# A change to a kernel

A Trainium2 kernel in Tile for eight cores. Each change is traced through the code before it is run; then its result is given, and at the end why.

## The inputs

From the reference program:

~~~python
kernel_name = 'mk_conv_attn_hybrid_d2_conv_nchw512_r2_37b21f'
~~~

The reference program's inputs, by name, type and shape, before any split over the cores:

~~~text
x: bfloat16 [16, 256, 32, 32]
L0_conv_Wq: bfloat16 [32, 256]
L0_conv_bq: bfloat16 [32]
L0_conv_Wk: bfloat16 [32, 256]
L0_conv_bk: bfloat16 [32]
L0_conv_Wv: bfloat16 [32, 256]
L0_conv_bv: bfloat16 [32]
L0_conv_Wo: bfloat16 [256, 32]
L0_conv_bo: bfloat16 [256]
L0_conv_gamma: bfloat16 [1]
L1_attn_K1_w: bfloat16 [256, 256]
L1_attn_K1_b: bfloat16 [256]
L1_attn_Q1_w: bfloat16 [256, 256]
L1_attn_K2_w: bfloat16 [256, 256]
L1_attn_K2_b: bfloat16 [256]
L1_attn_Q2_w: bfloat16 [256, 256]
L1_attn_V_w: bfloat16 [256, 256]
L1_attn_lambda_q1: bfloat16 [8, 1]
L1_attn_lambda_k1: bfloat16 [8, 1]
L1_attn_lambda_q2: bfloat16 [8, 1]
L1_attn_lambda_k2: bfloat16 [8, 1]
L1_attn_gn_w: bfloat16 [256]
L1_attn_gn_b: bfloat16 [256]
L1_attn_out_w: bfloat16 [256, 256]
L1_attn_out_b: bfloat16 [256]
L1_ffn_router: bfloat16 [256, 8]
L1_ffn_shared_gate: bfloat16 [256, 128]
L1_ffn_shared_up: bfloat16 [256, 128]
L1_ffn_shared_down: bfloat16 [128, 256]
L1_ffn_W_gate: bfloat16 [8, 256, 128]
L1_ffn_W_up: bfloat16 [8, 256, 128]
L1_ffn_W_down: bfloat16 [8, 128, 256]
~~~

## The kernel

This version passes the check below. Parts that the changes do not touch are left out, as marked.

~~~python
import concourse.bass as bass
from concourse import mybir
from concourse.kernels.custom_comms.operand import get_peer_info
from concourse.libnrt import PhysicalAddress
from concourse.replica_groups import logical_to_physical_core_id
BF = mybir.dt.bfloat16
F32 = mybir.dt.float32
I32 = mybir.dt.int32
AF = mybir.ActivationFunctionType
ALU = mybir.AluOpType
AX = mybir.AxisListType
NB = 2
C = 256
N = 1024
H = 8
E = 8
SCALE = 1.0 / (32.0 ** 0.5)
SAFE_SCORE = 60.0
QUIET = 4
def input_shard_spec():
    return {"x": (("core_a", "core_b", "hbm"), None, None, None)}
def kernel(tc, ins, outs):
    nc = tc.nc
    out = outs[0]
    V, S, G, T, D = nc.vector, nc.scalar, nc.gpsimd, nc.tensor, nc.sync
    from contextlib import ExitStack
    with ExitStack() as ctx:
        ctx.enter_context(nc.allow_low_precision(reason="bf16 activations"))
        W = ctx.enter_context(tc.tile_pool(name="w", bufs=1))
        A1 = ctx.enter_context(tc.tile_pool(name="act1", bufs=1))
        A2 = ctx.enter_context(tc.tile_pool(name="act2", bufs=2))
        P = ctx.enter_context(tc.tile_pool(name="ps", bufs=1, space=bass.MemoryType.PSUM))
        ET = mybir.EngineType
        with tc.manual_schedule(engines={ET.PE, ET.Activation, ET.DVE, ET.Pool}):
            body(tc, nc, ins, out, W, A1, A2, P, V, S, G, T, D)
def body(tc, nc, ins, out, W, A1, A2, P, V, S, G, T, D):
    cnt = [0]
    def nm(s):
        cnt[0] += 1
        return f"{s}{cnt[0]}"
    def wt(shape, dt=BF, name="w"):
        n = nm(name)
        return W.tile(shape, dt, name=n, tag=n)
    def psS():
        return P.tile([128, 1024], F32, name=nm("pS"), tag="S", bufs=3)
    fl = {"i": 0, "o": None, "hold": None, "tail": None}
    def psF():
        fl["i"] = fl["i"] ^ 1 if fl["o"] is None else fl["o"] ^ 1
        return P.tile([128, 512], F32, name=nm("pF"), tag=f"F{fl['i']}", bufs=1)[:]
    def psO():
        fl["o"] = (fl["i"] if fl["hold"] is None else fl["hold"]) ^ 1
        return P.tile([128, 512], F32, name=nm("pO"), tag=f"F{fl['o']}", bufs=1)
    def psG():
        if fl["tail"] is None:
            return psF()
        fl["tail"] = fl["tail"][1], fl["tail"][0]
        return fl["tail"][0]
    def pieces(ps_fn, start=0, width=512):
        n = 512
        for c in range(0, width, n):
            yield ps_fn()[:, 0:n], slice(start + c, start + c + n)
# ... lines 62 to 72 left out
    def row_bcast(ap, n):
        return ap.rearrange("(o c) -> o c", o=1).to_broadcast([128, n])
# ... lines 75 to 87 left out
    def col2(name):
        t = wt([128, 2])
        D.dma_start(out=t[:], in_=ins[name].rearrange("(m p) -> p m", p=128))
        return t
    wn = {}
    def load_w(n):
        t = A2.tile([128, 2, 256], BF, name="wn" + n, tag="a", bufs=10)
        D.dma_start(out=t[:], in_=ins[f"L1_attn_{n}_w"].rearrange("(m p) c -> p m c", p=128))
        wn[n] = t
# ... lines 97 to 104 left out
    lam_in = wt([128, 4, 8])
    for i, n in enumerate(("q1", "k1", "q2", "k2")):
        D.dma_start(out=lam_in[:, i, :], in_=row_bcast(ins["L1_attn_lambda_" + n].rearrange("a b -> (a b)"), 8))
    xt1 = wt([128, 2, N], name="x")
# ... lines 109 to 114 left out
    wu = wt([128, 9, 2, 128], name="wu")
    wd = wt([128, 9, 256], name="wd")
    for t, nsh, nex in ((wg, "gate", "W_gate"), (wu, "up", "W_up")):
        D.dma_start(out=t[:, 0, :, :], in_=ins["L1_ffn_shared_" + nsh].rearrange("(k p) h -> p k h", p=128))
        D.dma_start(out=t[:, 1:9, :, :].rearrange("p e k h -> p (e k) h"), in_=ins["L1_ffn_" + nex].rearrange("e (k p) h -> p (e k) h", p=128))
    D.dma_start(out=wd[:, 0, :], in_=ins["L1_ffn_shared_down"][:, :])
    D.dma_start(out=wd[:, 1:9, :], in_=ins["L1_ffn_W_down"].rearrange("e h c -> h e c"))
    ident = wt([128, 128], name="ident")
    G.memset(ident[:], 0.0)
# ... lines 124 to 151 left out
    def warm(n):
        if "t" not in wtile:
            wtile["t"] = P.tile([128, 512], F32, name=nm("pW"), tag="F1", bufs=1)
        for _ in range(n):
            T.matmul(wtile["t"][:], cen[:, 0, 0:128], cen[:].rearrange("p k c -> p (k c)"), start=True, stop=True)
    warm(13)
    pt = P.tile([128, 2048], BF, name="ptw", tag="S", bufs=3)
# ... lines 159 to 175 left out
    def prep_wo():
        pt = P.tile([128, 2048], BF, name="ptwo", tag="S", bufs=3)
        for m in range(2):
            T.transpose(pt[0:32, 128 * m:128 * m + 128], wo_n[:, m, :], ident[:])
        V.tensor_copy(woT[:], pt[0:32, 0:256].rearrange("p (m c) -> p m c", m=2))
        V.tensor_copy(wv32[:], wv_ext[:])
        V.tensor_reduce(womean[:], woTf, axis=AX.X, op=ALU.add)
        V.tensor_scalar(womean[:], womean[:], 1.0 / 256, None, ALU.mult)
        V.tensor_scalar(woTc[:], woTf, womean[:, 0:1], None, ALU.subtract)
        V.scalar_tensor_tensor(woTl[:], woTf, womean[:, 0:1], woTc[:], ALU.subtract, ALU.subtract)
# ... lines 186 to 190 left out
    def prep():
        for n in ("Q1", "K1", "V", "Q2", "K2", "out"):
            pt = psF().bitcast(BF) if n == "out" else psS()[:].bitcast(BF)
            for m in range(2):
                for k in range(2):
                    T.transpose(pt[:, 256 * k + 128 * m:256 * k + 128 * m + 128], wn[n][:, m, 128 * k:128 * k + 128], ident[:])
            t = wt([128, 2, 256], name="wT" + n)
            (V.tensor_copy if n == "out" else S.copy)(t[:], pt[:, 0:512].rearrange("p (k c) -> p k c", k=2))
            wT[n] = t
            yield
    def prep_lambda():
        l2 = wt([128, 2, 8], F32)
        lv = lam_in[:].rearrange("p (a b) h -> p a b h", b=2)
        V.tensor_tensor(l2[:], lv[:, :, 0, :], lv[:, :, 1, :], ALU.mult)
        S.activation(l2[:], l2[:], AF.Exp)
        V.tensor_tensor(neglam[:], l2[:, 1, :], l2[:, 0, :], ALU.subtract)
        V.tensor_scalar(neglam[:], neglam[:], -0.2, None, ALU.add)
    def prep_out():
        wom = wt([128, 2], F32)
        V.tensor_reduce(wom[:], wT["out"][:], axis=AX.X, op=ALU.add)
        V.tensor_scalar(wom[:], wom[:], 1.0 / 256, None, ALU.mult)
        for k in range(2):
            V.tensor_scalar(outTc[:, k, :], wT["out"][:, k, :], wom[:, k:k + 1], None, ALU.subtract)
        V.tensor_copy(outb32[:], outb[:])
        V.tensor_copy(gnw32[:], gnw[:])
        V.tensor_copy(outbc[:], center_cols(outb, psF))
        yield 0.0
    def small(shape, dt=F32, name="sm", bufs=4):
        return A2.tile(shape, dt, name=nm(name), tag=name + "_" + "_".join(map(str, shape)) + str(dt), bufs=bufs)
    def center_cols(col, ps_fn):
        ps = ps_fn()
        for m in range(2):
            for k in range(2):
                T.matmul(ps[:, m:m + 1], cen[:, k, 128 * m:128 * m + 128], col[:, k:k + 1], start=(k == 0), stop=(k == 1))
        return ps[:, 0:2]
    def rsqrt(v_in, n, eps, on_pool):
        if eps:
# ... lines 228 to 246 left out
    def tmp4(name):
        return A2.tile([128, 2, N], BF, name=nm(name), tag="tmp4", bufs=4)
    def ln_apply(tcen, dst, ps_fn, out):
        fill = ps_fn is psF
        sq = None if "sq" in out else tmp4("sq")
        def square(hf, m):
            sl = slice(512 * hf, 512 * hf + 512)
            if fill:
                G.tensor_tensor(sq[:, m, sl], tcen[:, m, sl], tcen[:, m, sl], ALU.mult)
            else:
                S.activation(sq[:, m, sl], tcen[:, m, sl], AF.Square)
        def inv_std(hs):
            n = 4 * len(hs)
            ps = ps_fn()
            for j in range(n):
                for k in range(2):
                    c = 512 * hs[0] + 128 * j
                    T.matmul(ps[:, j:j + 1], sq[:, k, c:c + 128], ones_col[:], start=(j == 0 and k == 0), stop=(j == n - 1 and k == 1), skip_group_check=True)
            r = rsqrt(ps[:, 0:n], n, 1e-5, not fill)
            hi = small([128, n], BF, name="rhi")
            V.tensor_copy(hi[:], r)
# ... lines 268 to 270 left out
        def scale(hf, hi, lo, j0):
            for pb, sl in pieces(ps_fn, 512 * hf):
                n = (sl.stop - sl.start) // 128
                for j in range(n):
                    o = pb[:, 128 * j:128 * j + 128]
                    jj = sl.start // 128 - j0 + j
                    T.matmul(o, hi[:, jj:jj + 1].to_broadcast([128, 128]), ident[:], start=True, stop=False, skip_group_check=True)
                    T.matmul(o, lo[:, jj:jj + 1].to_broadcast([128, 128]), ident[:], start=False, stop=True, skip_group_check=True)
                for m in range(2):
                    V.tensor_tensor(dst[:, m, sl], tcen[:, m, sl], pb, ALU.mult)
        if fill and "sq" not in out:
            for hf in range(2):
                for m in range(2):
                    square(hf, m)
            yield 5.4
        if fill or "sq" in out:
# ... lines 287 to 291 left out
            for hf in range(2):
                scale(hf, hi, lo, 0)
                yield 0.4
        else:
            for m in range(2):
                square(0, m)
# ... lines 298 to 309 left out
    def stage_l0(b, ps_fn):
        x = x_sb[b]
        pk = ps_fn()
        for rr in range(4):
            for k in range(2):
                T.matmul(pk[:, 0:256], wkpad[:, k, rr, :], x[:, k, 256 * rr:256 * rr + 256], start=(rr == 0 and k == 0), stop=(rr == 3 and k == 1))
        kt = A2.tile([128, 8, 32], F32, name=nm("kt"), tag="kt")
        V.tensor_scalar(kt[:].rearrange("p j d -> p (j d)"), pk[:, 0:256], bk4[:, 0:1], None, ALU.add)
# ... lines 318 to 323 left out
        qt = A2.tile([128, 8, 32], F32, name=nm("qt"), tag="qt")
# ... lines 325 to 337 left out
        at = small([32, 32], F32, name="l0at")
        V.transpose(at[:], a[:])
        yield 3.5
        m1 = A2.tile([32, 257], BF, name=nm("m1"), tag="m1")
        m1l = A2.tile([32, 256], BF, name=nm("m1l"), tag="m1l")
# ... lines 343 to 350 left out
        wc = A2.tile([128, 2, 256], BF, name=nm("weffc"), tag="weffc", bufs=1)
        wcl = A2.tile([128, 2, 256], BF, name=nm("weffl"), tag="weffl", bufs=1)
        wp = A2.tile([128, 2, 256], BF, name=nm("weff"), tag="weff")
# ... lines 354 to 366 left out
        beff = A2.tile([128, 2], F32, name=nm("beff"), tag="beff")
# ... lines 368 to 374 left out
        tcn = A2.tile([128, 2, N], F32, name=nm("tcen"), tag="tcen")
        st[b].update(beff=beff, tcen=tcn)
        for hf in range(2):
            for m in range(2):
                ms = slice(128 * m, 128 * m + 128)
                for pc, sl in pieces(ps_fn, 512 * hf):
                    fl["hold"] = fl["i"]
                    for wi, w_ in enumerate((wc, wcl)):
                        for k in range(2):
                            T.matmul(pc, w_[:, k, ms], x[:, k, sl], start=(wi == 0 and k == 0), stop=(wi == 1 and k == 1))
                        if wi == 0 and ps_fn is psF:
                            yield 0.0
                    fl["hold"] = None
                    V.tensor_scalar(tcn[:, m, sl], pc, beffc[:, m:m + 1], None, ALU.add)
                    yield 0.0
        for k in range(2):
            ks = slice(128 * k, 128 * k + 128)
            pe = psF()[:, 0:256]
            T.matmul(pe, m1[:, ks], woTf, start=True, stop=False, skip_group_check=True)
            T.matmul(pe[:, ks], ident[:], ident[:], start=False, stop=True, skip_group_check=True)
            V.tensor_copy(wp[:, k, :], pe)
        st[b].update(weff=wp)
        yield 1.4
    def stage_proj(b, ps_fn):
        xn = tmp4("xn")
        qk = {}
        for n in ("Q1", "K1", "Q2", "K2"):
            qk[n] = A2.tile([128, 2, N], BF, name=nm(n), tag="p" + n)
        v = vone[b]
        st[b].update(qk=qk)
        ln = ln_apply(st[b]["tcen"], xn, ps_fn, {})
        order = [("K1", 0, 1), ("Q2", 0, 0), ("K2", 0, 0), ("V", 0), ("V", 1), ("V", 2), ("V", 3), ("K2", 0, 1),
                 ("Q1", 0, 1), ("Q2", 0, 1), ("Q1", 1, 0), ("K1", 1, 0), ("K1", 1, 1), ("Q2", 1, 0), ("K2", 1, 0), ("K2", 1, 1), ("Q1", 1, 1), ("Q2", 1, 1)]
        first = [("Q1", 0, 0), ("K1", 0, 0)]
        if ps_fn is psF:
            yield from ln
            order = first + order
        else:
            next(ln)
            yield
            next(ln)
            for item in first:
                one(b, item, xn, ps_fn)
            yield
            yield from ln
        for item in order:
            one(b, item, xn, psF)
            yield 0.0
    def one(b, item, xn, ps_fn):
        qk, v = st[b]["qk"], vone[b]
        n = item[0]
        if n == "V":
            for jj in range(2):
# ... lines 428 to 431 left out
                V.tensor_copy(v[:, j, :, 0:32], pp.rearrange("p (h d) -> p h d", h=H))
        else:
            _, m, hf = item
            t = qk[n]
            for pp, sl in pieces(ps_fn, 512 * hf):
                for k in range(2):
                    T.matmul(pp, wT[n][:, k, 128 * m:128 * m + 128], xn[:, k, sl], start=(k == 0), stop=(k == 1))
                if ps_fn is not psF:
                    if n[0] == "K":
                        S.activation(t[:, m, sl], pp, AF.Identity, bias=kb32[n][:, m:m + 1])
                    else:
                        S.copy(t[:, m, sl], pp)
                elif n[0] == "K":
                    V.tensor_scalar(t[:, m, sl], pp, kb[n][:, m:m + 1], None, ALU.add)
                else:
                    V.tensor_copy(t[:, m, sl], pp)
        ready.add((b,) + item)
# ... lines 449 to 455 left out
    def stage_bound():
        cols = wt([128, 8], F32, name="bndc")
        for i in range(4):
            n, m = str(i // 2 + 1), i % 2
            ms = slice(128 * m, 128 * m + 128)
            pg = psF()
            for z, w_ in enumerate((wT["Q" + n], wT["K" + n])):
                for k in range(2):
                    T.matmul(pg[:, 128 * z:128 * z + 128], w_[:, k, ms], w_[:, k, ms], start=(k == 0), stop=(k == 1))
            gq = A2.tile([128, 128], F32, name=nm("gq"), tag="gq", bufs=1)
            gk = A2.tile([128, 128], F32, name=nm("gk"), tag="gk", bufs=1)
# ... lines 467 to 486 left out
        yield 3.0
        one = wt([128, 1], F32, name="bndu")
        V.memset(one[:], 1.0)
        pc = psF()
        T.matmul(pc[0:1, 0:1], ok[:], one[:], start=True, stop=True)
        V.tensor_copy(safe[:], pc[0:1, 0:1])
        yield 0.5
    def attn_by_max(b):
        qk, v = st[b]["qk"], vone[b]
        o = A2.tile([128, 8, C], BF, name=nm("o"), tag="o")
        st[b]["o"] = o
        for h in range(H):
            hg, rows = h // 4, slice(32 * (h % 4), 32 * (h % 4) + 32)
            for qt in range(8):
                outs_ = []
                for n in ("1", "2"):
                    ps = psS()
                    for z in range(2):
                        T.matmul(ps[:, 512 * z:512 * z + 512], qk["Q" + n][rows, hg, 128 * qt:128 * qt + 128], qk["K" + n][rows, hg, 512 * z:512 * z + 512], start=True, stop=True)
                    m = small([128, 1], name="smax")
                    V.tensor_reduce(m[:], ps[:], axis=AX.X, op=ALU.max, negate=True)
                    V.tensor_scalar(m[:], m[:], SCALE, None, ALU.mult)
                    a = A2.tile([128, 1024], BF, name=nm("a"), tag="a", bufs=10)
                    S.activation(a[:], ps[:], AF.Exp, scale=SCALE, bias=m[:, 0:1])
                    pt = psF().bitcast(BF)
                    for kt in range(8):
                        T.transpose(pt[:, 128 * kt:128 * kt + 128], a[:, 128 * kt:128 * kt + 128], ident[:])
                    at = A2.tile([128, 1024], BF, name=nm("a"), tag="a", bufs=10)
# ... lines 515 to 523 left out
                    V.tensor_scalar(t[:], po[:, 0:32], r[:, 0:1], None, ALU.mult)
                    outs_.append(t)
                V.tensor_tensor(o[:, qt, 32 * h:32 * h + 32], outs_[0][:], outs_[1][:], ALU.add)
        for hg in range(2):
            for qc in range(4):
                landed[b, hg, qc] = 0.0
    def attn(b):
        qk, v = st[b]["qk"], vone[b]
        o = A2.tile([128, 8, C], BF, name=nm("o"), tag="o")
        st[b]["o"] = o
        units = [(hg, qc, s, kp) for hg in range(2) for qc in range(4) for s in range(2) for kp in range(4)]
        live = {}
        def scores(u):
# ... lines 537 to 539 left out
            yield (b, "K" + n, hg, kp // 2)
            qq, kk = (qk["Q1"], qk["K1"]) if s == 0 else (qk["Q2"], qk["K2"])
            ps = [psS(), psS()]
            for k2 in range(2):
                kt = 2 * kp + k2
                for h in range(4):
                    T.matmul(ps[h // 2][:].rearrange("p (h k q) -> p h k q", h=2, k=2)[:, h % 2, k2, :],
                             kk[32 * h:32 * h + 32, hg, 128 * kt:128 * kt + 128],
                             qq[32 * h:32 * h + 32, hg, 256 * qc:256 * qc + 256], start=True, stop=True)
            aa = []
            for hp in range(2):
                a = A2.tile([128, 2, 2, 256], BF, name=nm("a"), tag="a", bufs=10)
                S.activation(a[:].rearrange("p h k q -> p (h k q)"), ps[hp][:], AF.Exp, scale=SCALE)
                aa.append(a)
            live[u] = aa
        def av(u):
# ... lines 556 to 562 left out
            for h in range(4):
                for k2 in range(2):
                    for qt in range(2):
                        first = kp == 0 and h == 0 and k2 == 0 and qt == 0
                        last = kp == 3 and h == 3 and k2 == 1 and qt == 1
                        T.matmul(pov[:, qt, h, :], aa[h // 2][:, h % 2, k2, 128 * qt:128 * qt + 128], v[:, 2 * kp + k2, 4 * hg + h, :],
                                 start=first, stop=last, skip_group_check=True)
            if kp < 3:
                return
            r = small([128, 2, 4], name="den")
            V.reciprocal(r[:], pov[:, :, :, 32])
            if s == 0:
                live["o1"] = A2.tile([128, 2, 4, 32], F32, name=nm("o1"), tag="o1", bufs=2)
                V.tensor_tensor(live["o1"][:], pov[:, :, :, 0:32], r[:].rearrange("p a (h o) -> p a h o", o=1).to_broadcast([128, 2, 4, 32]), ALU.mult)
            else:
                V.tensor_tensor(r[:], r[:], neglam[:, 4 * hg:4 * hg + 4].rearrange("p (o h) -> p o h", o=1).to_broadcast([128, 2, 4]), ALU.mult)
                o2 = A2.tile([128, 2, 4, 32], F32, name=nm("o2"), tag="o2", bufs=2)
                V.tensor_tensor(o2[:], pov[:, :, :, 0:32], r[:].rearrange("p a (h o) -> p a h o", o=1).to_broadcast([128, 2, 4, 32]), ALU.mult)
                (V if (b, hg, qc) == (1, 1, 3) else G).tensor_tensor(o[:, 2 * qc:2 * qc + 2, 128 * hg:128 * hg + 128],
                                live["o1"][:].rearrange("p a h d -> p a (h d)"), o2[:].rearrange("p a h d -> p a (h d)"), ALU.add)
                landed[b, hg, qc] = clock[0] + 2.8
            fl["o"], fl["i"] = None, fl["o"]
        yield from scores(0)
        n = len(units)
        for u in range(n):
            if u + 1 < n:
                yield from scores(u + 1)
            if u % 4 == 3:
                todo = [u - 3, u - 2]
            elif u % 4 == 0 and u:
                todo = [u - 2, u - 1]
            else:
                todo = []
            yield not todo
# ... lines 597 to 601 left out
    def stage_gn(b, k, ps_fn):
        o = st[b]["o"]
        if k == 0:
            st[b].update(oT=A2.tile([128, 2, N], BF, name=nm("oT"), tag="oT"), wA=A2.tile([128, 2, 256], BF, name=nm("wA"), tag="wA"),
                         wAc=A2.tile([128, 2, 256], BF, name=nm("wAc"), tag="wAc"), bc=A2.tile([128, 2], BF, name=nm("bc"), tag="bc"))
        oT, wA, wAc, bc = (st[b][n] for n in ("oT", "wA", "wAc", "bc"))
        stt = small([128, 4, 6], name="bst")
        for qc in range(4):
# ... lines 610 to 612 left out
            for j in range(2):
                T.transpose(ptv[:, 128 * j:128 * j + 128], o[:, 2 * qc + j, 128 * k:128 * k + 128], ident[:])
            if fl["tail"] is None:
                V.tensor_copy(oT[:, k, 256 * qc:256 * qc + 256], ptv[:, 0:256])
                V.bn_stats(stt[:, qc, :], oT[:, k, 256 * qc:256 * qc + 256])
            else:
                V.bn_stats(stt[:, qc, :], ptv[:, 0:256])
                S.copy(oT[:, k, 256 * qc:256 * qc + 256], ptv[:, 0:256])
# ... lines 621 to 631 left out
        V.scalar_tensor_tensor(var[:], ge[:, 0:1], ge[:, 2:3], ge[:, 1:2], ALU.mult, ALU.add)
        tail = fl["tail"] is not None
        rs = rsqrt(var[:], 1, 0, tail)
        yield 2.4
# ... lines 636 to 641 left out
    def stage_post(b, ps_fn):
# ... lines 643 to 647 left out
        biasc = A2.tile([128, 2], F32, name=nm("biasc"), tag="biasc")
# ... lines 649 to 653 left out
        bias = A2.tile([128, 2], F32, name=nm("bias"), tag="bias")
        V.tensor_tensor(bias[:], outb32[:], pb[:, 0:2], ALU.subtract)
        yield 1.2
        btot = A2.tile([128, 2], F32, name=nm("btot"), tag="btot")
# ... lines 658 to 661 left out
        for hf in range(2):
            for m in range(2):
# ... lines 664 to 667 left out
                sl = slice(512 * hf, 512 * hf + 512)
                (G if m else V).tensor_tensor(info["sq"][:, m, sl], tcn[:, m, sl], tcn[:, m, sl], ALU.mult)
                V.tensor_copy(thi[:, m, sl], tcn[:, m, sl])
                G.tensor_tensor(tlo[:, m, sl], tcn[:, m, sl], thi[:, m, sl], ALU.subtract)
                yield 1.8 if hf and m else 0.0
        xn2 = A2.tile([128, 2, N], BF, name=nm("xn2"), tag="xn2", bufs=1)
        yield from ln_apply(tcn, xn2, ps_fn, info)
        st[b].update(btot=btot, xn2=xn2)
        yield from router(b, ps_fn, thi, tlo, info["r"], False)
    def router(b, ps_fn, thi, tlo, rinv, tail):
# ... lines 678 to 680 left out
        for j in range(8):
            for i_, t_ in enumerate((thi, tlo)):
                for k in range(2):
                    T.matmul(pr[:, 8 * j:8 * j + 8], t_[:, k, 128 * j:128 * j + 128], rout[:, k, :], start=(j == 0 and i_ == 0 and k == 0),
                             stop=(j == 7 and i_ == 1 and k == 1), skip_group_check=True)
            if j == 3 and not tail:
                fl["hold"] = fl["i"]
                yield 0.0
                fl["hold"] = None
        for hf in range(2):
            V.tensor_tensor(lg[:, 4 * hf:4 * hf + 4, :], pr[:, 32 * hf:32 * hf + 32].rearrange("p (j e) -> p j e", e=8),
# ... lines 692 to 700 left out
        if tail:
            th = A2.tile([128, 8, 8], F32, name=nm("rth"), tag="rth", bufs=1)
            S.activation(th[:], ex[:], AF.Tanh, scale=0.5)
        else:
            S.activation(ex[:], ex[:], AF.Exp)
        sel = small([128, 8, 8], name="rsel", bufs=2)
        V.tensor_tensor(sel[:], lg[:], top[:, :, 1:2].to_broadcast([128, 8, 8]), ALU.is_ge)
        yield 1.0
        if tail:
            V.tensor_scalar(ex[:], th[:], -1.0, 1.0, ALU.mult, ALU.add)
            V.reciprocal(ex[:], ex[:])
            yield
            V.scalar_tensor_tensor(ex[:], th[:], 1.0, ex[:], ALU.add, ALU.mult)
        den = small([128, 8], name="rden")
        V.tensor_reduce(den[:], ex[:], axis=AX.X, op=ALU.add)
# ... lines 716 to 721 left out
        cw = A2.tile([128, 8, 8], BF, name=nm("cw"), tag="cw")
# ... lines 723 to 725 left out
    def base_start(b):
        x, oT, wA, wp = (x_sb[b],) + tuple(st[b][k] for k in ("oT", "wA", "weff"))
        st[b]["bps"] = [psS(), psS()]
        for m in range(2):
            for hf in range(2):
                sl = slice(512 * hf, 512 * hf + 512)
                for k in range(2):
                    T.matmul(st[b]["bps"][m][:, sl], wp[:, k, 128 * m:128 * m + 128], x[:, k, sl], start=(k == 0), stop=False, skip_group_check=True)
            yield
        for m in range(2):
            for hf in range(2):
                sl = slice(512 * hf, 512 * hf + 512)
                T.matmul(st[b]["bps"][m][:, sl], wA[:, 0, 128 * m:128 * m + 128], oT[:, 0, sl], start=False, stop=False, skip_group_check=True)
            yield
    def post_tail(b):
# ... lines 741 to 743 left out
        def bias_of(w_, c):
            for m in range(2):
                for k in range(2):
                    T.matmul(pa[:, c + m:c + m + 1], w_[:, k, 128 * m:128 * m + 128], bc[:, k:k + 1], start=(k == 0), stop=(k == 1))
        bias_of(outTc, 0)
        py = {}
        toks = [(0, 256), (256, 256), (512, 512)]
        def cols(t):
            return slice(toks[t][0], toks[t][0] + toks[t][1])
        def proj(t, m):
            py[t, m] = psF()[:, 0:toks[t][1]]
            for k in range(2):
                T.matmul(py[t, m], wAc[:, k, 128 * m:128 * m + 128], oT[:, k, cols(t)], start=(k == 0), stop=(k == 1))
        biasc = A2.tile([128, 2], F32, name=nm("biasc"), tag="biasc")
        V.tensor_tensor(biasc[:], outbc[:], pa[:, 0:2], ALU.subtract)
        sq, thi, tlo = tmp4("sq"), tmp4("thi"), tmp4("tlo")
        xn2 = A2.tile([128, 2, N], BF, name=nm("xn2"), tag="xn2", bufs=1)
        base = [[A2.tile([128, 512], F32, name=nm("base"), tag="a", bufs=10) for hf in range(2)] for m in range(2)]
        def resid(t, m):
            V.scalar_tensor_tensor(tcn[:, m, cols(t)], py[t, m], biasc[:, m:m + 1], tcn[:, m, cols(t)], ALU.add, ALU.add)
            S.activation(sq[:, m, cols(t)], tcn[:, m, cols(t)], AF.Square)
        inv = small([128, 8], name="rinv")
        def inv_std(t, v):
            c, n = toks[t][0], toks[t][1] // 128
            for j in range(n):
                for k in range(2):
                    T.matmul(v[:, j:j + 1], sq[:, k, c + 128 * j:c + 128 * j + 128], ones_col[:], start=(k == 0), stop=(k == 1), skip_group_check=True)
            ve = small([128, n], name="rs")
            V.tensor_scalar(ve[:], v[:, 0:n], 1e-5, None, ALU.add)
            G.tensor_tensor(inv[:, c // 128:c // 128 + n], ve[:], mhalf[:, 0:n], ALU.pow)
        def hilo(t):
            c, n = toks[t][0] // 128, toks[t][1] // 128
            hi = small([128, n], BF, name="rhi")
            V.tensor_copy(hi[:], inv[:, c:c + n])
            lo = small([128, n], BF, name="rlo")
            V.tensor_tensor(lo[:], inv[:, c:c + n], hi[:], ALU.subtract)
            return hi, lo
        def spread(t, hl):
            pb = psF()[:, 0:toks[t][1]]
            for j in range(toks[t][1] // 128):
                for i, w_ in enumerate(hl):
                    T.matmul(pb[:, 128 * j:128 * j + 128], w_[:, j:j + 1].to_broadcast([128, 128]), ident[:], start=(i == 0), stop=(i == 1), skip_group_check=True)
            return pb
        def scale(t, pb):
            for m in range(2):
                V.tensor_tensor(xn2[:, m, cols(t)], tcn[:, m, cols(t)], pb, ALU.mult)
        def base_end(m):
            for hf in range(2):
                sl = slice(512 * hf, 512 * hf + 512)
                T.matmul(bps[m][:, sl], wA[:, 1, 128 * m:128 * m + 128], oT[:, 1, sl], start=False, stop=True, skip_group_check=True)
        def split_hi(hf, m):
            sl = slice(512 * hf, 512 * hf + 512)
            S.copy(thi[:, m, sl], tcn[:, m, sl])
        def split_lo(hf):
            for m in range(2):
                sl = slice(512 * hf, 512 * hf + 512)
                G.tensor_tensor(tlo[:, m, sl], tcn[:, m, sl], thi[:, m, sl], ALU.subtract)
        def base_out(m):
            for hf in range(2):
                S.activation(base[m][hf][:], bps[m][:, 512 * hf:512 * hf + 512], AF.Identity, bias=btot[:, m:m + 1])
        wtile["t"] = pa
        proj(0, 0)
        proj(0, 1)
        resid(0, 0)
        resid(0, 1)
        proj(1, 0)
        base_end(0)
        inv_std(0, pv)
        warm(2)
        proj(1, 1)
        resid(1, 0)
        resid(1, 1)
        bias_of(wT["out"], 2)
        base_end(1)
        hl = hilo(0)
        pb = spread(0, hl)
        bias = A2.tile([128, 2], F32, name=nm("bias"), tag="bias")
        V.tensor_tensor(bias[:], outb32[:], pa[:, 2:4], ALU.subtract)
        btot = A2.tile([128, 2], F32, name=nm("btot"), tag="btot")
        V.tensor_tensor(btot[:], bias[:], st[b]["beff"][:], ALU.add)
        base_out(0)
        base_out(1)
        scale(0, pb)
        proj(2, 0)
        inv_std(1, pv[:, 8:16])
        resid(2, 0)
        def rest():
            split_hi(0, 0)
            split_hi(0, 1)
            split_lo(0)
            proj(2, 1)
            resid(2, 1)
            hl = hilo(1)
            yield
            scale(1, spread(1, hl))
            inv_std(2, psF())
            yield
            split_hi(1, 0)
            hl = hilo(2)
            yield
            scale(2, spread(2, hl))
            split_hi(1, 1)
            split_lo(1)
            yield
        st[b].update(xn2=xn2, base=base, rest=rest(), router=router(b, psF, thi, tlo, [inv[:, 0:4], inv[:, 4:8]], True))
    def ffn_out(b, hf, hh, ps_fn):
        x, oT, wA, wp, btot = (x_sb[b],) + tuple(st[b][k] for k in ("oT", "wA", "weff", "btot"))
        yo = A2.tile([128, 2, 2, 256], BF, name=nm("yo"), tag="yo", bufs=3)
        yout[2 * b + hf] = yo
        for m in range(2):
            ms = slice(128 * m, 128 * m + 128)
            for py, sl in pieces(ps_fn, 512 * hf):
                fl["hold"] = fl["i"]
                for k in range(2):
                    T.matmul(py, wp[:, k, ms], x[:, k, sl], start=(k == 0), stop=False)
                for k in range(2):
                    T.matmul(py, wA[:, k, ms], oT[:, k, sl], start=False, stop=False)
                for e in range(9):
                    T.matmul(py, wd[:, e, ms], hh[:, :, e, :], start=False, stop=(e == 8))
                    if ps_fn is psF and e % 2 == 0 and e < 8:
                        yield 0.0
                fl["hold"] = None
                if fl["tail"] is None:
                    V.tensor_scalar(yo[:, :, m, :], py.rearrange("p (q c) -> p q c", q=2), btot[:, m:m + 1], None, ALU.add)
                else:
                    S.activation(yo[:, :, m, :], py.rearrange("p (q c) -> p q c", q=2), AF.Identity, bias=btot[:, m:m + 1])
                yield 0.0
    def halves(ap):
        return ap.rearrange("p (q c) -> p q c", q=2)
    def bcast_cw(b, ps_fn):
        cw = st[b]["cw"]
        cwT = A2.tile([8, N], BF, name=nm("cwT"), tag="cwT", bufs=1)
        for hf in range(2):
            for pc, sl in pieces(ps_fn, 512 * hf):
                for c in range(sl.start, sl.stop, 128):
                    T.matmul(pc[0:8, c - sl.start:c - sl.start + 128], cw[:, c // 128, :], ident[:], start=True, stop=True)
                V.tensor_copy(cwT[:, sl], pc[0:8, :])
            D.dma_start(out=cwd[b, hf], in_=cwT[:, 512 * hf:512 * hf + 512])
            yield 1.0
    def load_cb(b, hf):
        r = []
        for q in range(2):
            cb = A2.tile([128, 4, 512], BF, name=nm("cb"), tag="tmp4", bufs=4)
            D.dma_start(out=cb[:], in_=cwd[b, hf, 4 * q:4 * q + 4].rearrange("(o e) n -> o e n", o=1).to_broadcast([128, 4, 512]))
            r += [cb[:, e, :] for e in range(4)]
        return r
    def stage_ffn_fill(b, ps_fn, ship):
        xn2 = st[b]["xn2"]
        yield from bcast_cw(b, ps_fn)
        for hf in range(2):
            sl = slice(512 * hf, 512 * hf + 512)
            cb = load_cb(b, hf)
            hh = A2.tile([128, 2, 9, 256], BF, name=nm("hh"), tag="hh", bufs=1)
            for e in range(9):
                g = A2.tile([128, 512], BF, name=nm("g"), tag="g", bufs=3)
                for pg, cs in pieces(ps_fn, 512 * hf):
                    for k in range(2):
                        T.matmul(pg, wg[:, e, k, :], xn2[:, k, cs], start=(k == 0), stop=(k == 1))
                    V.tensor_copy(g[:, cs.start - 512 * hf:cs.stop - 512 * hf], pg)
                th = A2.tile([128, 512], F32, name=nm("th"), tag="th", bufs=2)
                S.activation(th[:], g[:], AF.Tanh, scale=0.5)
                yield 0.0
                gu = A2.tile([128, 512], BF, name=nm("gu"), tag="gu", bufs=2)
                for pu, cs in pieces(ps_fn, 512 * hf):
                    for k in range(2):
                        T.matmul(pu, wu[:, e, k, :], xn2[:, k, cs], start=(k == 0), stop=(k == 1))
                    rl = slice(cs.start - 512 * hf, cs.stop - 512 * hf)
                    V.scalar_tensor_tensor(gu[:, rl], g[:, rl], 0.5, pu, ALU.mult, ALU.mult)
                if e == 0:
                    V.scalar_tensor_tensor(hh[:, :, e, :], halves(th[:]), 1.0, halves(gu[:]), ALU.add, ALU.mult)
                else:
                    gt = A2.tile([128, 512], BF, name=nm("gt"), tag="gt", bufs=2)
                    V.scalar_tensor_tensor(gt[:], th[:], 1.0, gu[:], ALU.add, ALU.mult)
                    G.tensor_tensor(hh[:, :, e, :], halves(gt[:]), halves(cb[e - 1]), ALU.mult)
                yield 0.0
            yield from ffn_out(b, hf, hh, ps_fn)
            for qh in range(2):
                ship(2 * b + hf, qh, yout[2 * b + hf])
            yield 0.0
    def stage_ffn_tail(b, ship):
        xn2, base, rt = (st[b][k] for k in ("xn2", "base", "router"))
        hall = A2.tile([128, 2, 9, 256], BF, name=nm("hh"), tag="hh", bufs=1)
        slots = {}
        for q in range(4):
            if q < 2:
                slots[q] = [hall[:, q, 4 * i:min(4 * i + 4, 9), :] for i in range(3)]
            else:
                slots[q] = [A2.tile([128, 4, 256], BF, name=nm("hq"), tag="a", bufs=10)[:] for i in range(3)]
        yo = [A2.tile([128, 2, 2, 256], BF, name=nm("yo"), tag="yo", bufs=3) for _ in range(2)]
        cbs = {}
        def gate(q, p0):
            sl = slice(256 * q, 256 * q + 256)
            n = min(2, 9 - p0)
            p = psS()[:].rearrange("p (z e q) -> p z e q", z=2, e=2)
            for z, w_ in enumerate((wg, wu)):
                for i in range(n):
                    for k in range(2):
                        T.matmul(p[:, z, i, :], w_[:, (p0 + i + 1) % 9, k, :], xn2[:, k, sl], start=(k == 0), stop=(k == 1))
            g = A2.tile([128, 2, 256], BF, name=nm("g"), tag="g", bufs=3)
            S.activation(g[:, 0:n, :], p[:, 0, 0:n, :], AF.Silu)
            V.tensor_tensor(slots[q][p0 // 4][:, p0 % 4:p0 % 4 + n, :], g[:, 0:n, :], p[:, 1, 0:n, :], ALU.mult)
        def spread_cw(q, p0):
            cw = st[b]["cw"]
            pc = psF()
            for i in range(2):
                for j in range(2):
                    T.matmul(pc[:, 256 * i + 128 * j:256 * i + 128 * j + 128], cw[:, 2 * q + j, p0 + i:p0 + i + 1].to_broadcast([128, 128]), ident[:], start=True, stop=True)
            if p0 % 4 == 0:
                cbs[q, p0 // 4] = A2.tile([128, 4, 256], BF, name=nm("cq"), tag="a", bufs=10)
            S.copy(cbs[q, p0 // 4][:, p0 % 4:p0 % 4 + 2, :], pc.rearrange("p (e c) -> p e c", e=2))
        def weigh(q, i):
            V.tensor_tensor(slots[q][i], slots[q][i], cbs[q, i][:], ALU.mult)
        def outs_(q, ship):
            hf, cl = q // 2, slice(256 * (q % 2), 256 * (q % 2) + 256)
            ps = [psF()[:, 0:256] for m in range(2)]
            for es in ((range(0, 4), range(4, 9)) if q == 3 else (range(9),)):
                for m in range(2):
                    for e in es:
                        T.matmul(ps[m], wd[:, (e + 1) % 9, 128 * m:128 * m + 128], slots[q][e // 4][:, e % 4, :], start=(e == 0), stop=(e == 8))
            for m in range(2):
                V.tensor_tensor(yo[hf][:, q % 2, m, :], ps[m], base[m][hf][:, cl], ALU.add)
                if q == 3:
                    ship(2 * b + 1, 1, yo[1], (m,))
            if q < 3:
                ship(2 * b + hf, q % 2, yo[hf])
        rest = st[b]["rest"]
        gate(0, 0)
        next(rest)
        gate(0, 2)
        next(rest)
        gate(0, 4)
        next(rest)
        gate(0, 6)
        next(rest)
        gate(0, 8)
        gate(1, 0)
        for q, p in ((1, 2), (1, 4), (1, 6), (1, 8), (2, 0), (2, 2)):
            gate(q, p)
            next(rt)
        gate(2, 4)
        run(rt)
        def half(q, i):
            spread_cw(q, 4 * i)
            spread_cw(q, 4 * i + 2)
        gate(2, 6)
        half(0, 0)
        gate(2, 8)
        weigh(0, 0)
        half(0, 1)
        half(1, 0)
        gate(3, 0)
        weigh(0, 1)
        weigh(1, 0)
        outs_(0, ship)
        half(1, 1)
        half(2, 0)
        gate(3, 2)
        weigh(1, 1)
        weigh(2, 0)
        outs_(1, ship)
        half(2, 1)
        half(3, 0)
        gate(3, 4)
        weigh(2, 1)
        half(3, 1)
        weigh(3, 0)
        outs_(2, ship)
        gate(3, 6)
        weigh(3, 1)
        gate(3, 8)
        outs_(3, ship)
    yout = {}
    cwd = nc.dram_tensor("cwd", [NB, 2, 8, 512], BF)
    recvs = [nc.dram_tensor(f"recv{i}", [4, 2, 8, 2, 128, 256], BF) for i in range(2)]
    recv = recvs[0]
    outv = out.rearrange("(r b) (m p) (f h) w -> b f m p r (h w)", b=2, m=2, f=2)
    def send(cc, sem, blk, qh, yo, ms, recv):
        mm = slice(ms[0], ms[-1] + 1)
        for arm in tc.SwitchCoreId([mybir.EngineType.Pool], n=128):
            base = arm.logical - arm.logical % 8
            r = arm.logical % 8
            if r == 0:
                tot = 0
                for q in range(1, 8):
                    src = PhysicalAddress.from_phys(logical_to_physical_core_id(base + q, arm.node_id_4), node_id=arm.node_id_4)
                    tot += bin(peer_mask(src, arm.pa)).count("1")
                cc.wait_entry_barrier(synchronizes=[])
                cc.wait_inc(sem, tot, acquire=[recv[blk, qh, 1:8, mm]])
            else:
                dst = PhysicalAddress.from_phys(logical_to_physical_core_id(base, arm.node_id_4), node_id=arm.node_id_4)
                cc.remote_dma(recv[blk, qh, r, mm].rearrange("m p c -> p m c"), yo[:, qh, mm], remote_sem=sem,
                              pid=dst.pnc, routing_id=dst.rid, dma_engine_mask=peer_mask(arm.pa, dst))
    def store(blk, qh, yo, ms, recv):
        b, hf = blk // 2, blk % 2
        cs = slice(256 * qh, 256 * qh + 256)
        mm = slice(ms[0], ms[-1] + 1)
        D.dma_start(out=outv[b, hf, mm, :, 0, cs].rearrange("m p c -> p m c"), in_=yo[:, qh, mm, :])
        D.dma_start(out=outv[b, hf, mm, :, 1:8, cs].rearrange("m p r c -> (m p) r c"), in_=recv[blk, qh, 1:8, mm].rearrange("r m p c -> (m p) r c"))
    def chain(*gs):
        for g in gs:
            yield from g()
    def run(*gens):
        gens = list(gens)
        while gens:
            for g in list(gens):
                try:
                    next(g)
                except StopIteration:
                    gens.remove(g)
    class Fill:
        def __init__(self, *streams):
            self.gens, self.at = list(streams), [0.0] * len(streams)
            self.gap, self.last = 0.8, -9.0
            self.mid = None
            self.order = list(range(len(streams)))
        def step(self, i):
            v = next(self.gens[i], "over")
            if v == "over":
                self.at[i] = 1e12
                return False
            self.mid = i if fl["hold"] is not None else None
            self.at[i] = clock[0] + (0.9 if v == "wait" else v or 0.0)
            return v != "wait"
        def any_step(self):
            for i in self.order if self.mid is None else [self.mid]:
                if self.at[i] <= clock[0] + 0.1 and self.step(i):
                    self.last = clock[0]
                    return
        def offer(self, room):
            clock[0] += 0.92
            if room and clock[0] >= self.last + self.gap:
                self.any_step()
        def need(self, key):
            while key not in ready:
                if self.mid is not None:
                    self.step(self.mid)
                    continue
                for i in reversed(range(len(self.gens))):
                    if self.step(i):
                        break
        def over(self):
            return min(self.at) >= 1e12
    def weave(main, fill, side=iter(())):
        for what in main:
            if isinstance(what, tuple):
                fill.need(what)
            else:
                fill.offer(what)
                next(side, None)
    def after(what, gen):
        while what not in ready:
            yield "wait"
        yield from gen()
    def note(key, gen):
        yield from gen()
        ready.add(key)
    l0 = stage_l0(0, psS)
    pr = prep()
    next(l0)
    next(l0)
    prep_wo()
    next(pr)
    next(pr)
    warm(1)
    next(l0)
    next(pr)
    V.tensor_scalar(gbo[:], bo_c[:], gam[:, 0:1], None, ALU.mult)
    V.tensor_scalar(gboc[:], center_cols(bo_c, psS), gam[:, 0:1], None, ALU.mult)
    warm(5)
    next(l0)
    next(pr)
    warm(3)
    next(l0)
    next(l0)
    next(pr)
    warm(4)
    next(l0)
    warm(1)
    for _ in range(3):
        next(l0)
    for n in ("K1", "K2"):
        V.tensor_copy(kb32[n][:], kb[n][:])
    proj0 = stage_proj(0, psS)
    next(proj0)
    next(l0)
    prep_lambda()
    warm(3)
    next(proj0)
    next(proj0)
    def rest0():
        for v in proj0:
            yield v
        for _ in pr:
            yield 0.0
        yield from prep_out()
        for v in l0:
            yield v
    left = [128]
    def mark(b, g, midway=None):
        for i, v in enumerate(g):
            if i == 128 and midway:
                midway()
            if b == 1 and not isinstance(v, tuple):
                left[0] -= 1
                v = v and (left[0] >= QUIET or fill.mid is not None)
            yield v
        ready.add((b, "end"))
    cms = []
    def open_cc():
        cm = tc.collective(replica_groups=[list(range(8))], shared_outs=[r[:] for r in recvs], sems=17)
        cms.append(cm)
        cms.append(cm.__enter__())
        yield 0.0
    def ship(blk, qh, yo, ms=(0, 1), again=0):
        cc, rcv = cms[1], recvs[again]
        send(cc, cc.sems[9 * again + 2 * blk + qh + (ms == (1,))], blk, qh, yo, ms, rcv)
        with tc.If(pid == 0):
            store(blk, qh, yo, ms, rcv)
    def slow_down():
        fill.gap = 1.0
        yield "wait"
    proj1 = stage_proj(1, psF)
    def proj1a():
        for v in proj1:
            yield v
            if (1, "Q2", 0, 1) in ready:
                break
        ready.add("proj1a")
    fill = Fill(chain(lambda: stage_gn(0, 0, psG), lambda: note("gn0", lambda: stage_gn(0, 1, psG)), lambda: stage_gn(1, 0, psG), lambda: stage_gn(1, 1, psG)),
                chain(rest0, slow_down, lambda: stage_l0(1, psF), proj1a, lambda: after((0, "end"), open_cc), lambda: after("gn0", lambda: stage_post(0, psF)),
                      lambda: stage_ffn_fill(0, psF, ship)),
                after("proj1a", lambda: chain(lambda: proj1, stage_bound)))
    wtile.clear()
    weave(mark(0, attn(0)), fill)
    fill.gap = 0.8
    weave(mark(1, attn(1), lambda: fill.order.sort(key=(0, 2, 1).index)), fill)
    n_safe = nc.values_load(safe[0:1, 0:1], min_val=0, max_val=128)
    wtile.clear()
    clock[0] = 1e9
    gt = psS()
    fl["tail"] = gt[:, 0:512], gt[:, 512:1024]
    bs = base_start(1)
    dum = small([1, 1], name="dum")
# ... lines 1187 to 1198 left out
    post_tail(1)
    stage_ffn_tail(1, ship)
    fl["tail"] = None
    with tc.If(n_safe < 128):
        for b in range(NB):
# ... lines 1204 to 1208 left out
            run(stage_post(b, psF))
            run(stage_ffn_fill(b, psF, lambda *a: ship(*a, again=1)))
    cms[0].__exit__(None, None, None)
def peer_mask(src, dst):
    return get_peer_info(src, dst).peer_dma_mask
~~~

## The check

Each version is built for the chip and then run in the instruction-level simulator with its race detector on. The run must end, and the outputs must be finite and agree with the reference within bounds. A version can fail by a data race, a semaphore race, a deadlock, NaN or inf, wrong values, a read of memory that it has not written, or a refusal by the build. The simulator fills memory that was never written with NaN and refuses most reads of bytes that still belong to an earlier tile. Tile gives a tile its slot at its first write; tiles of one tag take their slots in the order in which the code first writes them, while other ready work may be reordered; a deadlock over slots is found when the kernel is built.

## Change 1, to the kernel above

~~~diff
--- before.py
+++ after.py
@@ -949,23 +949,30 @@
                 for j in range(2):
                     T.matmul(pc[:, 256 * i + 128 * j:256 * i + 128 * j + 128], cw[:, 2 * q + j, p0 + i:p0 + i + 1].to_broadcast([128, 128]), ident[:], start=True, stop=True)
             if p0 % 4 == 0:
-                cbs[q, p0 // 4] = A2.tile([128, 4, 256], BF, name=nm("cq"), tag="a", bufs=10)
+                cbs[q, p0 // 4] = A2.tile([128, 4, 256], BF, name=nm("cq"), tag="th", bufs=2)
             S.copy(cbs[q, p0 // 4][:, p0 % 4:p0 % 4 + 2, :], pc.rearrange("p (e c) -> p e c", e=2))
         def weigh(q, i):
             V.tensor_tensor(slots[q][i], slots[q][i], cbs[q, i][:], ALU.mult)
         def outs_(q, ship):
             hf, cl = q // 2, slice(256 * (q % 2), 256 * (q % 2) + 256)
-            ps = [psF()[:, 0:256] for m in range(2)]
-            for es in ((range(0, 4), range(4, 9)) if q == 3 else (range(9),)):
-                for m in range(2):
-                    for e in es:
-                        T.matmul(ps[m], wd[:, (e + 1) % 9, 128 * m:128 * m + 128], slots[q][e // 4][:, e % 4, :], start=(e == 0), stop=(e == 8))
+            one = psF()
+            ps = [one[:, 256 * m:256 * m + 256] for m in range(2)] if q < 3 else [one[:, 0:256], psF()[:, 0:256]]
+            order = [(m, e) for es in ((range(0, 4), range(4, 9)) if q == 3 else (range(9),)) for m in range(2) for e in es]
+            for n, (m, e) in enumerate(order):
+                T.matmul(ps[m], wd[:, (e + 1) % 9, 128 * m:128 * m + 128], slots[q][e // 4][:, e % 4, :], start=(e == 0), stop=(e == 8), skip_group_check=True)
+                if q < 3 and n % 4 == 1 and n < 16:
+                    fl["i"] = bank[0]
+                    spread_cw(q + 1, 2 * (n // 4))
+                if n == 0:
+                    bank[0] = fl["i"]
+            fl["i"] = bank[0]
             for m in range(2):
                 V.tensor_tensor(yo[hf][:, q % 2, m, :], ps[m], base[m][hf][:, cl], ALU.add)
                 if q == 3:
                     ship(2 * b + 1, 1, yo[1], (m,))
             if q < 3:
                 ship(2 * b + hf, q % 2, yo[hf])
+        bank = [None]
         rest = st[b]["rest"]
         gate(0, 0)
         next(rest)
@@ -982,35 +989,28 @@
             next(rt)
         gate(2, 4)
         run(rt)
-        def half(q, i):
-            spread_cw(q, 4 * i)
-            spread_cw(q, 4 * i + 2)
         gate(2, 6)
-        half(0, 0)
+        spread_cw(0, 0)
         gate(2, 8)
+        spread_cw(0, 2)
+        gate(3, 0)
         weigh(0, 0)
-        half(0, 1)
-        half(1, 0)
-        gate(3, 0)
+        spread_cw(0, 4)
+        spread_cw(0, 6)
+        gate(3, 2)
         weigh(0, 1)
+        outs_(0, ship)
         weigh(1, 0)
-        outs_(0, ship)
-        half(1, 1)
-        half(2, 0)
-        gate(3, 2)
+        gate(3, 4)
         weigh(1, 1)
+        outs_(1, ship)
         weigh(2, 0)
-        outs_(1, ship)
-        half(2, 1)
-        half(3, 0)
-        gate(3, 4)
+        gate(3, 6)
         weigh(2, 1)
-        half(3, 1)
+        outs_(2, ship)
         weigh(3, 0)
-        outs_(2, ship)
-        gate(3, 6)
+        gate(3, 8)
         weigh(3, 1)
-        gate(3, 8)
         outs_(3, ship)
     yout = {}
     cwd = nc.dram_tensor("cwd", [NB, 2, 8, 512], BF)
~~~

### Trace

1. The diff, hunk by hunk.
 - `spread_cw`: the `cq` tile moves from tag "a" (bufs=10) to tag "th" (bufs=2).
 - `outs_`: for q<3 one PSUM tile holds both m halves; for q=3 there are two tiles. Matmuls gain `skip_group_check=True`. Spreads of q+1 go between the matmuls, with `fl["i"]` restored from `bank[0]`.
 - `bank = [None]` is new.
 - `half` is removed, and the order of `gate`, `spread_cw`, `weigh` and `outs_` calls is rewritten.

2. Tag "th" size. `stage_ffn_fill` allocates [128, 512] F32, 2048 bytes per partition; `cq` is [128, 4, 256] BF, also 2048. Both have bufs=2, so the tag does not grow. Tag "a" loses users, and its other tiles still set its size.

3. Tag "a" without `cq`. The tail holds `base` (4 tiles) and `hq` (3 each for q=2 and q=3), 10 tiles for 10 slots. Earlier occupants are the attention `a` tiles, whose `av` readers are emitted before the tail. Each of the ten takes a slot once in the tail, so none of them waits on another. The fallback's `a` tiles come after `outs_(3)`, the last reader.

4. Do two "th" slots suffice for `cq`? First writes run (0,0), (0,1), (1,0), (1,1), (2,0), and so on. (0,0) and (0,1) replace `th` tiles of the block 0 FFN, read by earlier-emitted DVE instructions. (1,0) is first written inside `outs_(0)` at n=1 and needs the slot of (0,0), whose last reader `weigh(0, 0)` is emitted after `gate(3, 0)`, hence earlier. (1,1) is first written at n=9 and needs (0,1), read by `weigh(0, 1)`, placed just before `outs_(0, ship)`. In `outs_(1)`, (2,0) and (2,1) need `weigh(1, 0)` and `weigh(1, 1)`; both precede it. In `outs_(2)`, (3,0) and (3,1) need `weigh(2, 0)` and `weigh(2, 1)`; both precede it. Every slot wait points to an earlier-emitted instruction, so no cycle arises here.

5. Which spreads are issued? `order` for q<3 has 18 entries, n=0..17. The condition `n % 4 == 1 and n < 16` holds at n=1, 5, 9, 13, giving `2 * (n // 4)` = 0, 2, 4, 6. n=17 is excluded by the bound. All eight experts of q+1 are covered: p0=0 and 2 fill (q+1, 0), 4 and 6 fill (q+1, 1). The tile is created at p0=0 and 4, before it is indexed. For q=0, four explicit calls cover 0, 2, 4, 6 before the weighs that read them. For q=2 the spreads serve q=3, and `outs_(3)` issues none.

6. PSUM bank toggling. Could a spread take the bank holding the open sum? `psF` toggles `fl["i"]` when `fl["o"]` is None. Printed `attn` resets it in `fl["o"], fl["i"] = None, fl["o"]`. Lines 741 to 743 of `post_tail` and 1187 to 1198 are left out, so whether `psO` is called there is not visible. The old `outs_` for q=3, however, interleaved two live `psF` tiles (e 0-3 of m=0, e 0-3 of m=1, then m=0 again); with `fl["o"]` fixed, both would have been on one bufs=1 tag and the build would have deadlocked. Toggling therefore holds.

7. Toggling by hand. Let the spreads of q=0 take A, B, A, B. `outs_(0)`: `one` is A and is first written at n=0, after which `bank[0]`=A. At n=1 `fl["i"]`=A, so the spread takes B; at n=5, 9 and 13 the reset makes it B again. The end restores A. `outs_(1)`: `one` is B, whose last holder is the spread of (1, p0=6), copied out by ScalarE earlier. Its spreads take A, whose last holder is the sum of `outs_(0)`, read by the two DVE adds emitted earlier. `outs_(2)`: A for the sum, B for spreads. `outs_(3)`: B, then A; A's sum was read by the adds of `outs_(2)`. `one` is always first written before any spread. No wait points forward, and PE never writes a live bank.

8. Accumulation bits. Does m=1 in the same bank destroy m=0? The order for q<3 is all nine e of m=0, then all nine of m=1. The Trainium skill's PSUM page states that a start matmul clears the written bits of the whole 2 KiB bank, not the data. At n=9 the start for m=1 clears bits over columns 0:256, but m=0 had its last addition at n=8 and nothing adds there again, so its data stays. Columns 256:512 are overwritten at e=0 and accumulate over e=1..8. The intervening spreads start only in the other bank. For q=3 the two groups are open together, but in separate banks.

9. PSUM access between engines. The DVE adds read `ps[0]` and `ps[1]` after n=17, emitted after every write to that tile; the tile dependency orders them. Each add has one PSUM input, `base` being SBUF. ScalarE reads the spread bank while PE continues in the sum's bank, a different bank. PE's next spread into the same bank waits for the ScalarE copy through the bufs=1 tag. That holds without relying on queue timing.

10. Operands and data readiness. `outs_(0)` reads slots filled by gates of q=0 and both weighs. For q=2, `gate(2, 8)` precedes the q=0 weighs and `weigh(2, 1)` precedes `outs_(2)`. For q=3, `weigh(3, 0)` follows gates (3,0) and (3,2); `weigh(3, 1)` follows (3,4) and (3,6); (3,8) also precedes `outs_(3)`. The unweighted index 8 maps to `wd` row 0, the shared expert, as in the old formula. `cw` is complete after `run(rt)`.

11. Names and engine queues. `one` and `order` are local to `outs_`, so the outer function `one` is untouched. `bank` is a closure assigned before the first call. On PE, an inner spread waits for ScalarE's preceding copy; ScalarE waits for earlier gates' PSUM, earlier spreads and the weighs of step 4. DVE waits only on earlier gates, copies and sums. The emission order itself satisfies every wait, so the in-order queues cannot lock.

12. Shipping. `ship` still follows both adds for q<3 and each m for q=3, with unchanged semaphore indices; no increments or waits change. Weighing: the riskiest new access is the m=1 start in the bank that holds the finished m=0 sum, closed by `for m in range(2) for e in es` finishing m=0 first. Two-slot reuse of "th" is closed by the weighs preceding each `outs_`. No printed line gives a failure, so the forecast is a pass; the remaining doubt is in left-out lines.

Verdict before the run: it passes the check (chance of passing: 90 in 100).

### Result

The version passed the check.

## Why change 1 passed

A near version deadlocked:

~~~text
concourse.bass_interp.DeadlockException: Deadlock detected!
Tile cq1165_7009 (needed by I-7010, InstTensorCopy from kernel.py::953) is waiting for a slot of tag 'a' of pool 'act2' (bufs=10); all of that tag's slots are held by base1068_6358, base1069_6359, base1070_6360, base1071_6361, cq1162_6988, hq1086_6432, hq1087_6433, hq1088_6434, hq1089_6435, hq1090_6436.
Tile pF1166_7015 (needed by I-7016, InstMatmult from kernel.py::950) is waiting for a slot of tag 'F0' of pool 'ps' (bufs=1); all of that tag's slots are held by pF1164_7004.
If the tiles on a line above must be live at the same time, raise bufs= for their tag or give some of them another tag.
[cut]
~~~

From that version to this one:

~~~diff
--- before.py
+++ after.py
@@ -950,5 +950,5 @@
                     T.matmul(pc[:, 256 * i + 128 * j:256 * i + 128 * j + 128], cw[:, 2 * q + j, p0 + i:p0 + i + 1].to_broadcast([128, 128]), ident[:], start=True, stop=True)
             if p0 % 4 == 0:
-                cbs[q, p0 // 4] = A2.tile([128, 4, 256], BF, name=nm("cq"), tag="a", bufs=10)
+                cbs[q, p0 // 4] = A2.tile([128, 4, 256], BF, name=nm("cq"), tag="th", bufs=2)
             S.copy(cbs[q, p0 // 4][:, p0 % 4:p0 % 4 + 2, :], pc.rearrange("p (e c) -> p e c", e=2))
         def weigh(q, i):
~~~

Most exposed are the `cq` tiles, now first written inside an open sum. In `outs_(1)`, `spread_cw(q + 1, 2 * (n // 4))` creates the tiles of q=2, group 0 at n=1 and group 1 at n=9, while `weigh(2, 0)` and `weigh(2, 1)` come only after that `outs_`.

The near version kept `cq` on tag 'a'. Its message lists the ten holders: four `base`, five `hq` and `cq1162`. A fifth `hq` is first written by `gate(3, 4)`, after `outs_(0)`, and the two `base` tiles of hf=0 are last read by the adds of `outs_(1)`. With all four `base` still held, the stop is in `outs_(1)`, and `cq1165` is group 1 of q=2. The copy into `cq1165` lacks a slot, so `pF1164` stays in F0 and the matmul for `pF1166` cannot start. The remaining sum matmuls sit behind it on PE. The adds that release the two `base` tiles of hf=0, and `weigh(2, 0)`, which releases `cq1162`, follow those matmuls: a cycle.

`tag="th", bufs=2` breaks it. The two tiles that `outs_(q)` writes take the slots of q's own two, whose weighs both stand before `outs_(q)`. Tag 'a' then has exactly 4 + 6 tail tiles for ten slots. The rule comes from the message and the code: a slot must be freed by something not behind its waiter.

The passing kernel had `cq` on tag 'a' too, but its spreads stood outside the sums, in `half(2, 0)` and its like.

The trace in hindsight. The forecast was right. Step 4 decided it, by pairing each new `cq` with the weigh that frees its slot; step 3 is the other half, the count of ten tail tiles left on tag 'a'. Recounted, n=1, 5, 9, 13 of 18, 2048 bytes per tile, and the A/B sequence of step 7 agree with the code. No step that the pass rests on is false. Step 11's "only" is too narrow: the first write of the second tail `yo` on DVE also waits, through `bufs=3`, for the sends and stores that read an earlier `yo`, and the first inner spread of `outs_(1)` and of `outs_(2)` waits for DVE adds, as step 7 says. All of these are emitted earlier, so its conclusion stands. Step 6 met left-out lines and closed by inference from the old interleaved sums of q=3; the near message fits that, with `pF1164` and `pF1166` both on F0. The pass settles, for the simulator, the doubt over `fl["o"]` and the second group's start in the shared bank. The chip was not run.

To carry over. When tile allocations are moved inside an open accumulation, list the tag's live tiles at each first write and check that the reader freeing the needed slot is not behind that first write.
